# A change to a kernel

A Trainium2 kernel in raw Bass. Each change is traced through the code before it is run; then its result is given, and at the end why.

## The inputs

From the reference program:

~~~python
kernel_name = 'mk_gps_d1_gnn_r32_6d92fe'
~~~

The reference program's inputs, by name, type and shape:

~~~text
x: float32 [625, 1024]
src: int32 [10000]
dst: int32 [10000]
L0_gnn_W: float32 [4, 1024, 256]
L0_gnn_a_l: float32 [4, 256]
L0_gnn_a_r: float32 [4, 256]
L0_mix_w_qkv: float32 [1024, 3072]
L0_mix_w_o: float32 [1024, 1024]
L0_ffn_weight: float32 [1024, 1024]
L0_ffn_bias: float32 [1024]
~~~

## The kernel

This version passes the check below. Parts that the changes do not touch are left out, as marked.

~~~python
import concourse.bass as bass
from concourse import mybir
from contextlib import ExitStack
def gps_layer(nc, x, edges, a_lr, weights, ffn_weights, bias, out):
    f32, f32r, bf16 = mybir.dt.float32, mybir.dt.float32r, mybir.dt.bfloat16
    f16, i16, i32, fp8 = mybir.dt.float16, mybir.dt.int16, mybir.dt.int32, mybir.dt.float8e4
    ALU, ACT = mybir.AluOpType, mybir.ActivationFunctionType
    AX = mybir.AxisListType
    ds = bass.ds
    N, D = x.shape
    P = 125
    NT = N // P
    KT = D // 128
    HEADS, F = 4, 256
    CH = 512
    DK, PAIR = 64, 128
    NPAIR = D // PAIR
    HP = NPAIR // 2
# ... lines 19 to 22 left out
    SPART = (N + 2) // 3
# ... lines 24 to 27 left out
    TILES = UNITS * UT
# ... lines 29 to 41 left out
    SLOPE, LN_EPS, DEN_EPS = 0.2, 1e-5, 1e-6
    Z_CH, KV_CH = 2, 4
    N1 = N // 2 // 2 * 2
    HALVES = [(slice(0, N1), slice(0, N1)), (slice(N1 - N % 2, N), slice(N1, N))]
# ... lines 46 to 49 left out
    NU = D // CH * KT
    ctx = ExitStack()
    with ctx:
# ... lines 53 to 55 left out
        KVO, CNT, MSK, ELB, GAT = 150592, 154752, 161024, 167296, 172320
        PHI, TERN, TMP, FRAW, IOTA, END = 174752, 184992, 193184, 203424, 207520, 209472
        ctx.enter_context(nc.sbuf_tensor("arena", [128, END], mybir.dt.uint8))
        def at(name, shape, dtype, offset):
            return nc.alloc_sbuf_tensor_at(name, shape, dtype, offset=base + offset)
        def sb(name, shape, dtype=f32):
            return ctx.enter_context(nc.sbuf_tensor(name, shape, dtype))
# ... lines 63 to 65 left out
        z_parts = at("z_parts", [P, 4, NT, CH], f32r, AREA)
        z_hi, z_lo = [z_parts[:, 0], z_parts[:, 3]], [z_parts[:, 1], z_parts[:, 2]]
        k_sb = at("k_sb", [P, NT, CH], f32, AREA + 40960)
        v_sb = at("v_sb", [P, NT, HP, 2, DK + 1], f32, AREA + 51200)
# ... lines 70 to 85 left out
        route_c = at("route_c", [P, RSLOTS, BG, TILES, TWO], f16, AREA + 32256)
        HOME = AREA + 61696
        count_iota = at("count_iota", [128, SPART, TWO], f16, HOME)
        unit_col = at("unit_col", [P, UPAD], i32, HOME + 1696)
        slot_v = at("slot_v", [128, TILES], f16, HOME + 1920)
        slot_f = at("slot_f", [128, 2, TILES], f32, HOME + 2144)
        slot_d = at("slot_d", [128, TILES], f16, HOME + 3008)
        slot_s = at("slot_s", [128, TILES], f16, HOME + 3232)
        alr_first = at("alr_first", [P, 2, 2, F], f32, TERN)
        alr_late, alr_last = at("alr_late", [P, 3, F], f32, HOME), at("alr_last", [P, F], f32, IOTA + 928)
        alr = [[alr_first[:, i // 2, i % 2, :] for i in range(4)], [alr_late[:, i, :] for i in range(3)] + [alr_last[:]]]
        OH_AT = [o + 5376 * i for o in (AREA + 30720, CNT) for i in range(5)]
        onehot_d = [at(f"onehot_d{i}", [128, BG, P, TWO], f16, o) for i, o in enumerate(OH_AT)]
        onehot_s = [at(f"onehot_s{i}", [128, BG, SPART, TWO], f16, o + 2016) for i, o in enumerate(OH_AT)]
        wo_hi = at("wo_hi", [128, KT, D], f32r, AREA)
        wo_lo = at("wo_lo", [128, KT, D], f32r, AREA + 32768)
        w_raw = at("w_raw", [128, QUAD, CH], f32, RAW)
# ... lines 103 to 109 stand in the diff
        q_t = at("q_t", [128, NPAIR, N], f32, CNT)
        score = at("score", [P, 2, N], f32, GAT)
        exp_a = at("exp_a", [P, N], f32, GAT + 5024)
        exp_b = at("exp_b", [P, N], f32, GAT + 7552)
        prob = at("prob", [P, 2, N], f32, GAT + 10080)
        pt_hi = at("pt_hi", [P, NT, P], f32r, GAT + 15104)
        pt_lo = at("pt_lo", [P, NT, P], f32r, GAT + 17632)
        diag = at("diag", [P, 2, NT, P], f32, FRAW)
        junk = [at("junk", [P, ELS, F], f32, AREA + 30720 + 5 * 5376), at("junk_late", [P, ELS, F], f32, FRAW)]
        normed = at("normed", [P, NT, D], f32, RAW)
        norm_t = at("norm_t", [128, KT, N], f32, 20480)
        level = at("level", [128, 2, KT, P], f32, TMP)
        f_raw = at("f_raw", [128, 2, CH], f32, FRAW)
        above = at("above", [128, 2, CH], fp8, IOTA)
        bias_sb = at("bias_sb", [P, D], f32, PHI)
        quant_t = at("quant_t", [128, 2, KT, 128], bf16, PHI + 4096)
        tmp = at("tmp", [P, NT, CH], f32, TMP)
        rows = at("rows", [P, 2, D], f32, TMP)
        ident = sb("ident", [128, 128])
        ones = sb("ones", [128, 128])
        zeros = sb("zeros", [P, CH], f16)
# ... lines 131 to 134 left out
        sm = sb("sm", [P, UPS, 6])
        ssum = sb("ssum", [P, UPS])
        rsum = sb("rsum", [P, UPS])
        den = sb("den", [P, 2, 2 * NPAIR])
        amax = sb("amax", [P, NT])
        extremes = sb("extremes", [P, NT, 6])
        abs_sum = sb("abs_sum", [128, NU + 1])
        scales = sb("scales", [128, 8])
        ps = ctx.enter_context(nc.psum_tensor("ps", [128, 8, 512], f32))
        pt_ps = ps[:, 5:8, :].rearrange("p b (c q) -> p (b c) q", q=128)
        AGG = 7
        def sem(name):
            return ctx.enter_context(nc.semaphore(name))
        edges_in, alr_in, alr_late_in, bias_in = sem("edges_in"), sem("alr_in"), sem("alr_late_in"), sem("bias_in")
        act_hi_in = sem("act_hi_in")
        x_in = [sem(f"x_in{t}") for t in range(NT)]
        raw_in = [sem(f"raw_in{s}") for s in range(QUAD)]
        f_in = [sem(f"f_in{s}") for s in range(2)]
        consts = sem("consts")
        zeros_in = sem("zeros_in")
        kv_zero = sem("kv_zero")
        edge, masks, totals, ranked = sem("edge"), sem("masks"), sem("totals"), sem("ranked")
        routes, route_used = sem("routes"), sem("route_used")
        slots, cols_ready, count_out = sem("slots"), sem("cols_ready"), sem("count_out")
        oh_ready, oh_used = sem("oh_ready"), sem("oh_used")
        count_done = sem("count_done")
        bank_free = sem("bank_free")
        ln_s, ln_r, ln_std = sem("ln_s"), sem("ln_r"), sem("ln_std")
        row_mid, row_ready, row_t = sem("row_mid"), sem("row_ready"), sem("row_t")
        act_ready = sem("act_ready")
        up = sem("up")
        w_hi_ready, w_ready = sem("w_hi_ready"), sem("w_ready")
        w_lo_z = sem("w_lo_z")
        buckets_in = sem("buckets_in")
        w_used = sem("w_used")
        proj_done = sem("proj_done")
        z_hi_ready, z_used = sem("z_hi_ready"), sem("z_used")
        el = sem("el")
        diag_ready = sem("diag_ready")
        el_ps, el_free = sem("el_ps"), sem("el_free")
        st = sem("st")
# ... lines 176 to 181 left out
        q_done, q_min, q_exp, q_ready = sem("q_done"), sem("q_min"), sem("q_exp"), sem("q_ready")
        ones_v, kv_done, kv_free = sem("ones_v"), sem("kv_done"), sem("kv_free")
        f_abs, fscale, fs_ps = sem("f_abs"), sem("fscale"), sem("fs_ps")
        f_above, f_tern = sem("f_above"), sem("f_tern")
        num_done, at_den, at_rec, attn_ready = sem("num_done"), sem("at_den"), sem("at_rec"), sem("attn_ready")
        attn_t, attn_hi, attn_lo = sem("attn_t"), sem("attn_hi"), sem("attn_lo")
# ... lines 188 to 191 left out
        held, quant, quant_ready = sem("held"), sem("quant"), sem("quant_ready")
        biased, ffn_done, y_ready, stored = sem("biased"), sem("ffn_done"), sem("y_ready"), sem("stored")
        LNB = 11
        KEPT = 3
        PARTS = [(0, CH), (CH, D)]
        LAST_PARTS = [(0, CH), (CH, CH + CH // 2), (CH + CH // 2, D)]
        NUNIT = HEADS * NT
        UNIT_STEPS = [5, 6, 7, 9, 10, 11, 12, 13, 14, 15]
        PHI_UNIT = UNIT_STEPS.index(KT + 1)
        EL_STEP = 1
        def unit(u):
            return u // NT, u % NT
        def row_ps(t, b):
            return ps[:, (5, 3, 1)[t % 3] + b, :].rearrange("p (c q) -> p c q", q=128)[:, :, :P]
        def stream_q(i):
            return RQ + i if i < QUAD else RQ + QUAD + 2 * (i - QUAD) + 1
        def stream_o(i):
# ... lines 209 to 215 stand in the diff
            return 2 * (t % 2) + i
        def norm_bank(t, b):
            return ps[:, 4 + 2 * (t % 2) + b, :].rearrange("p (c q) -> p c q", q=128)[:, :, :P]
        def norm_part(t, b):
            return norm_t[:, 4 * b:4 * b + 4, t * P:(t + 1) * P] if t < KEPT else norm_bank(t, b)
        block = ctx.enter_context(nc.Block())
        @block.sync
        def _(sp):
            CUTS = [(0, P // 16 * 16), (P // 16 * 16, P)]
            for lo, hi in CUTS:
                sp.dma_start(edge_i[lo:hi, :, :], edges.rearrange("a (p t) -> p a t", p=P)[lo:hi, :, :])\
                  .then_inc(edges_in, 16)
            for t in range(NT):
                if t == NT - 1:
                    for s in range(QUAD):
                        sp.dma_start(w_raw[:, s, :], weights[s]).then_inc(raw_in[s], 16)
                for lo, hi in CUTS:
                    sp.dma_start(x_sb[lo:hi, t, :], x[t * P + lo:t * P + hi, :]).then_inc(x_in[t], 16)
            def load_quad(q, z=False):
                for s in range(QUAD):
# ... lines 236 to 239 left out
                    sp.dma_start(w_raw[:, s, :], weights[ds(q * QUAD + s, 1)].rearrange("a p n -> p (a n)"))\
# ... lines 241 to 243 left out
            for lo, hi in CUTS:
                sp.dma_start(alr_first[lo:hi].rearrange("p s a f -> p s (a f)"),
                             bass.AP(a_lr.tensor, 0, [[0, hi - lo], [D, 2], [1, CH]])).then_inc(alr_in, 16)
# ... lines 247 to 256 left out
            with sp.Fori(QA, NSTREAM // QUAD) as q:
                load_quad(q)
                for s in range(2):
                    u = q * 2 + (s + 2 - 2 * QA)
                    sp.wait_ge(f_tern, u - 1)
                    sp.dma_start(f_raw[:, s, :], ffn_weights[ds(u, 1)].rearrange("a p n -> p (a n)"))\
# ... lines 263 to 269 left out
            for t in range(NT):
                for i, (lo, hi) in enumerate(parts_of(t)):
                    sp.wait_ge(y_ready, 2 * t + i + 1)
                    for r0, r1 in CUTS:
                        sp.dma_start(out[t * P + r0:t * P + r1, lo:hi], x_sb[r0:r1, t, lo:hi]).then_inc(stored, 16)
            sp.wait_ge(stored, 2 * 16 * (2 * NT + 1))
        @block.gpsimd
        def _(pool):
            pool.memset(zeros[:], 0.0).then_inc(zeros_in, 1)
            pool.iota(count_iota[:], [[1, SPART], [0, TWO]], base=0, channel_multiplier=0,
                      allow_small_or_imprecise_dtypes=True).then_inc(consts, 1)
            pool.memset(ones[:], 1.0).then_inc(consts, 1)
            pool.memset(ones_h[:], 1.0).then_inc(consts, 1)
            pool.memset(ident[:], 0.0).then_inc(consts, 1)
            pool.wait_ge(consts, 4)
            pool.affine_select(out=ident[:], in_=ident[:], compare_op=ALU.not_equal, fill=1.0, base=0,
                               pattern=[[-1, 128]], channel_multiplier=1).then_inc(consts, 1)
            pool.affine_select(out=below[:], in_=ones_h[:], compare_op=ALU.is_gt, fill=0.0, base=0,
                               pattern=[[1, P]], channel_multiplier=-1).then_inc(consts, 1)
            def lo_unit(s, n):
                pool.wait_ge(w_hi_ready, n + 1)
                pool.tensor_tensor(w_lo[:, s, :], w_raw[:, s, :], w_hi[:, s, :].bitcast(f32),
# ... lines 292 to 298 stand in the diff
                for g in range(2 * KT):
                    if g in UNIT_STEPS:
                        pool.wait_ge(agg_free, j * UPS + (UNIT_STEPS.index(g) + 2))
                    lo_unit(g % QUAD, j * 2 * KT + (ZU + QUAD + g))
            def lo_q(i):
                pool.wait_ge(w_hi_ready, stream_q(i) + 1)
                pool.tensor_tensor(w_lo[:, i % QUAD, :], w_raw[:, stream_q(i) % QUAD, :],
                                   w_hi[:, i % QUAD, :].bitcast(f32), ALU.subtract).then_inc(w_ready, 1)
            def lo_o(i):
                c, k = i // KT, i % KT
                pool.wait_ge(w_hi_ready, stream_o(i) + 1)
                pool.tensor_tensor(wo_lo[:, k, c * CH:(c + 1) * CH], w_raw[:, stream_o(i) % QUAD, :],
                                   wo_hi[:, k, c * CH:(c + 1) * CH].bitcast(f32),
                                   ALU.subtract).then_inc(w_ready, 1)
            for i in range(NU):
                lo_o(i)
                if i + QUAD < NU:
                    lo_q(i + QUAD)
            pool.wait_ge(bias_in, 2 * 16)
            for t in range(NT):
# ... lines 319 to 321 left out
                for lo in range(0, D, D // 4):
                    sl = slice(lo, lo + D // 4)
                    pool.tensor_tensor(x_sb[:, t, sl], x_sb[:, t, sl], bias_sb[:, sl], ALU.add).then_inc(biased, 1)
        @block.scalar
        def _(act):
            def hi_unit(slot):
                act.activation(w_hi[:, slot, :], w_raw[:, slot, :], ACT.Copy).then_inc(w_hi_ready, 1)
            def row(t):
# ... lines 330 to 332 left out
                act.activation(rows[:, t % 2, :], x_sb[:, t, :], ACT.Identity, bias=ln[:, t, 8:9], scale=ln[:, t, 6:7])\
# ... lines 334 to 381 left out
            for k in range(KT - 1):
# ... lines 383 to 386 left out
                elif k in (QUAD, QUAD + 1):
                    abs_of(2 * k)
                    abs_of(2 * k + 1)
            for nt in range(NT):
                act.wait_ge(proj_done, nt + 1)
                act.wait_ge(z_used, nt + 1)
                act.activation(tmp[:, nt, :], ps[:P, nt, :], ACT.Copy).then_inc(bank_free, 1)
# ... lines 394 to 404 left out
            for nt in range(NT):
                act.wait_ge(proj_done, NT + (nt + 1))
                act.activation(z_late[:, nt, :], ps[:P, nt, :], ACT.Copy).then_inc(bank_free, 1)
            step_split(1, KT - 1, 4)
            act.wait_ge(count_done, 8)
            for nt in range(NT):
                act.activation(counts[:, nt, :2 * SPART], ps[:P, nt, :2 * SPART], ACT.Copy).then_inc(count_out, 1)
            for b in range(3):
                n = min(2, NT - 2 * b)
                act.activation(counts[:, 2 * b:2 * b + n, 2 * SPART:],
                               ps[:P, NT + b, :n * SPART].rearrange("p (n s) -> p n s", s=SPART)[:, :, :N - 2 * SPART],
                               ACT.Copy).then_inc(count_out, 1)
            act.dma_start(alr_late[:, :2, :], bass.AP(a_lr.tensor, CH, [[0, P], [F, 2], [1, F]])).then_inc(alr_late_in, 16)
            act.dma_start(alr_late[:, 2, :], bass.AP(a_lr.tensor, D + CH, [[0, P], [1, F]])).then_inc(alr_late_in, 16)
            split_z(1, z_late)
            def copy_k(j):
                for nt in range(NT):
                    act.wait_ge(proj_done, (j * 2 + Z_CH) * NT + (nt + 1))
                    act.wait_ge(k_ready, j * NT + (nt + 1))
                    act.activation(tmp[:, nt, :], ps[:P, nt, :], ACT.Copy).then_inc(bank_free, 1)
# ... lines 425 to 434 left out
            with act.Fori(0, 2) as j:
                for g in range(2 * KT):
# ... lines 437 to 451 left out
                    elif g == 2 * KT - 1:
                        for nt in range(NT):
# ... lines 454 to 456 left out
                            act.activation(v_sb[:, nt, :, :, 0:DK],
                                           ps[:P, nt, :].rearrange("p (r h f) -> p r h f", h=2, f=DK),
# ... lines 459 to 463 left out
            def hi_at(dst, pos):
                act.wait_ge(raw_in[pos % QUAD], 16 * (pos // QUAD + 1))
                act.activation(dst, w_raw[:, pos % QUAD, :], ACT.Copy).then_inc(w_hi_ready, 1)
# ... lines 467 to 473 left out
            def exp_q(r):
                for h, (_, kept) in enumerate(HALVES):
                    act.wait_ge(q_min, 2 * r + h + 1)
                    act.activation(q_t[:, r, kept], q_t[:, r, kept], ACT.Exp).then_inc(q_exp, 1)
            def attn_hi_part(t, b):
                act.wait_ge(attn_t, 2 * t + b + 1)
                act.activation(act_hi[:, 4 * b:4 * b + 4, t * P:(t + 1) * P],
                               ps[:, 4 + b, :].rearrange("p (c q) -> p c q", q=128)[:, :, :P],
# ... lines 482 to 484 left out
            for i in range(NU):
                hi_at(wo_hi[:, i % KT, i // KT * CH:(i // KT + 1) * CH], stream_o(i))
# ... lines 487 to 494 left out
            def second_rows(t):
                act.wait_ge(ln_b, LNB * t + LNB)
                for h in range(2):
                    half = slice(h * CH, (h + 1) * CH)
# ... lines 499 to 526 left out
        def _(dve):
            def rstd_step(i, c, signal, n, stride=1):
                if i > 0:
                    dve.wait_ge(signal, n + stride * (i - 1) + 1)
                if i == 0:
                    dve.reciprocal(c[:, 2:3], c[:, 1:2]).then_inc(signal, 1)
                elif i == 1:
                    dve.tensor_scalar(c[:, 3:4], c[:, 2:3], c[:, 0:1], c[:, 2:3],
                                      ALU.mult, ALU.mult).then_inc(signal, 1)
                elif i == 2:
# ... lines 537 to 540 left out
            def buckets():
# ... lines 542 to 561 left out
                dve.tensor_tensor(member.rearrange("p (b e) -> p b e", e=ET), bucket_iota[:],
                                  edge_c.rearrange("p (o e) -> p o e", o=1).broadcast_to([P, NB, ET]),
# ... lines 564 to 579 left out
            def places():
                before, total = ps[:P, 7, :NB], ps[:P, 7, NB:2 * NB]
# ... lines 582 to 596 left out
                dve.tensor_tensor(place[:], upto[:, 1:].rearrange("p (b e) -> p b e", e=ET),
                                  bucket[:, 6, :].rearrange("p (b o) -> p b o", o=1).broadcast_to([P, NB, ET]),
# ... lines 599 to 610 left out
            def unit_columns():
                u = [unit_t[:, i, :] for i in range(4)]
                dve.tensor_tensor(unit_b[:], bucket[:, 2, :].rearrange("p (o b) -> p o b", o=1).broadcast_to([P, UPAD, NB]),
                                  count_iota[:P, :UPAD, 0:1].broadcast_to([P, UPAD, NB]), ALU.is_le).then_inc(ranked, 1)
# ... lines 615 to 625 left out
            def route_onehots(i):
# ... lines 627 to 629 left out
                def of(t, n):
                    return t[:, BATCH * i:BATCH * (i + 1)].rearrange("p (g o t) -> p g o t", o=1, t=TWO).broadcast_to([P, BG, n, TWO])
                def counted(n):
                    return count_iota[:P, :n, :].rearrange("p (o n) t -> p o n t", o=1).broadcast_to([P, BG, n, TWO])
# ... lines 634 to 637 left out
            def decode():
                dve.wait_ge(route_used, NROUTE)
                dve.tensor_copy(slot_v[:], ps[:, 7, :TILES]).then_inc(slots, 1)
# ... lines 641 to 649 left out
            def count_onehots(i):
# ... lines 651 to 653 left out
                def of(t, n):
                    return t[:, BATCH * i:BATCH * i + TWO * g].rearrange("p (g o t) -> p g o t", o=1, t=TWO).broadcast_to([128, g, n, TWO])
                def counted(n):
                    return count_iota[:, :n, :].rearrange("p (o n) t -> p o n t", o=1).broadcast_to([128, g, n, TWO])
                dve.tensor_tensor(onehot_d[slot][:, :g], counted(P), of(slot_d, P), ALU.is_equal).then_inc(oh_ready, 1)
                dve.tensor_tensor(onehot_s[slot][:, :g], counted(SPART), of(slot_s, SPART), ALU.is_equal).then_inc(oh_ready, 1)
            def statistics(t):
                dve.wait_ge(x_in[t], 2 * 16)
                for h in range(2):
                    dve.bn_stats(bn[:, h, :], x_sb[:, t, h * CH:(h + 1) * CH]).then_inc(ln_s, 1)
# ... lines 664 to 674 left out
            def split_lo(t):
                for b in range(2):
                    sl = (slice(None), slice(4 * b, 4 * b + 4), slice(t * P, (t + 1) * P))
# ... lines 678 to 726 left out
            def z_dots(c, nt, heads=(0, 1)):
                src = (tmp, z_late)[c]
                for a in heads:
                    for side in range(2):
# ... lines 731 to 734 left out
                        dve.scalar_tensor_tensor(
                            out=junk[c][:, 2 * a + side, :], in0=src[:, nt, a * F:(a + 1) * F], scalar=1.0,
# ... lines 737 to 743 left out
            def diagonals(j):
                for a in range(2):
# ... lines 746 to 748 left out
                    dve.tensor_tensor(diag[:, a, :, :],
                                      ident[:P, :P].rearrange("p (a q) -> p a q", a=1).broadcast_to([P, NT, P]),
                                      elr[:, :, col:col + 1].broadcast_to([P, NT, P]), ALU.mult).then_inc(diag_ready, 1)
            def scale_of():
                dve.wait_ge(fs_ps, 1)
                dve.tensor_scalar(scales[:, 0:1], ps[:, 7, 0:1], 1.0 / (D * D), None, ALU.mult).then_inc(fscale, 1)
# ... lines 755 to 791 left out
            dve.memset(v_sb[:, :, :, :, DK:DK + 1], 1.0).then_inc(ones_v, 1)
# ... lines 793 to 800 left out
            def scores(u, j):
# ... lines 802 to 805 left out
                dve.tensor_scalar(er, elr[:, dt, ds(j * 2 + (HEADS + a), 1)], 0.0, None, ALU.add).then_inc(st, 1)
# ... lines 807 to 833 left out
            def add_gat(u, j):
# ... lines 835 to 838 left out
                dve.reciprocal(rsum[:, u:u + 1], rsum[:, u:u + 1]).then_inc(rs, 1)
                dve.wait_ge(rs, un * 2 + 2)
                dve.wait_ge(agg_done, un + 2)
                cols = ds(j * 2 * F + a * F, F)
                dve.scalar_tensor_tensor(x_sb[:, dt, cols], ps[:P, AGG, :F], rsum[:, u:u + 1],
                                         x_sb[:, dt, cols], ALU.mult, ALU.add).then_inc(agg_free, 1)
            for j in range(2):
# ... lines 846 to 856 left out
                for u in range(UPS):
                    if u == PHI_UNIT:
                        for nt in range(NT):
                            phi_min(j, nt)
                    take(u, j)
                    if u + 2 < UPS:
                        scores(u + 2, j)
                    if u + 1 < UPS:
                        probs(u + 1, j)
                    if PHI_UNIT <= u < PHI_UNIT + NT:
                        phi_end(j, u - PHI_UNIT)
                    elif j == 0:
                        nt, a = late.pop(0)
                        z_dots(1, nt, [a])
                    add_gat(u, j)
                if j == 0:
                    for nt, a in late:
                        z_dots(1, nt, [a])
                    dve.wait_ge(el, Z_CH * NT * ELS + 1)
# ... lines 876 to 888 stand in the diff
                if u >= 2:
                    dve.wait_ge(f_tern, u - 1)
                dve.tensor_scalar(above[:, b, :], f_raw[:, b, :], scales[:, 1:2], None, ALU.is_gt,
                                  saturate=False).then_inc(f_above, 1)
                dve.wait_ge(f_above, u + 1)
# ... lines 894 to 920 stand in the diff
                dve.tensor_tensor(act_lo[sl], ps[:, 4 + b, :].rearrange("p (c q) -> p c q", q=128)[:, :, :P],
                                  act_hi[sl].bitcast(f32), ALU.subtract).then_inc(attn_lo, 1)
            def q_ps(r, h):
                cols, kept = HALVES[h]
                return ps[:, 2 * (r % 2) + h, kept.start - cols.start:kept.stop - cols.start]
            for r in range(NPAIR):
# ... lines 927 to 935 stand in the diff
                                      ALU.min).then_inc(q_min, 1)
                for h, (_, kept) in enumerate(HALVES):
                    dve.wait_ge(q_exp, 2 * r + h + 1)
                    dve.scalar_tensor_tensor(q_t[:, r, kept], q_ps(r, h), 1.0,
                                             q_t[:, r, kept], ALU.add, ALU.max).then_inc(q_ready, 1)
                if r < NPAIR - 1:
                    ternary(2 * r)
                    ternary(2 * r + 1)
            def minimum(t, i):
                lo, hi = parts_of(t)[i]
                dve.tensor_reduce(extremes[:, t, 2 * i + 1:2 * i + 2], x_sb[:, t, lo:hi], axis=AX.X,
                                  op=ALU.min).then_inc(x1, 1)
            def second_ln(t):
                parts = parts_of(t)
                n, c = LNB * t, ln[:, t, :]
                piece = min(hi - lo for lo, hi in parts)
                for i, (lo, hi) in enumerate(parts):
                    p = 2 * t + i
                    dve.wait_ge(wo_done, p + 1)
                    dve.tensor_tensor_reduce(out=x_sb[:, t, lo:hi], in0=ps[:P, part_bank(t, i), :hi - lo],
# ... lines 956 to 959 left out
                    for at_ in range(lo, hi, piece):
                        last = dve.bn_stats(bn[:, at_ // piece, :], x_sb[:, t, at_:at_ + piece])
                        last.then_inc(x1 if at_ + piece == hi else ln_p, 1)
                    if i + 1 < len(parts):
                        minimum(t, i)
                np_ = len(parts)
# ... lines 966 to 974 left out
                dve.wait_ge(ln_std, NT + t + 1)
                rstd_step(0, c, ln_b, n + 3, 2)
                dve.wait_ge(x1, 3 * (2 * t + np_))
                dve.tensor_scalar(extremes[:, t, :2 * np_], extremes[:, t, :2 * np_], c[:, 7:8], None,
                                  ALU.add).then_inc(ln_b, 1)
                rstd_step(1, c, ln_b, n + 3, 2)
                dve.wait_ge(ln_b, n + 5)
                dve.tensor_reduce(c[:, 8:9], extremes[:, t, :2 * np_], axis=AX.X, op=ALU.max,
                                  apply_absolute_value=True).then_inc(ln_b, 1)
                rstd_step(2, c, ln_b, n + 3, 2)
                dve.wait_ge(ln_b, n + 8)
                rstd_step(3, c, ln_b, n + 3, 2)
                dve.wait_ge(ln_b, n + 9)
                if t == 0:
                    dve.tensor_tensor(amax[:, 0:1], c[:, 8:9], c[:, 6:7], ALU.mult).then_inc(ln_b, 1)
                else:
# ... lines 991 to 1001 stand in the diff
                        ternary(2 * NPAIR - 2 + t)
                second_ln(t)
            dve.wait_ge(gm_ps, 1)
            dve.reduce_max(scales[:, 6:7], ps[:, 3, :P], axis=AX.X).then_inc(gm, 1)
            dve.wait_ge(gm, 1)
            dve.reciprocal(scales[:, 4:5], scales[:, 6:7]).then_inc(gm, 1)
            dve.wait_ge(gm, 2)
            dve.tensor_scalar(scales[:, 7:8], scales[:, 4:5], 127.0, None, ALU.mult).then_inc(gm, 1)
            dve.wait_ge(gm, 3)
            def quantise(t):
                for step, b in [(0, 0), (1, 0), (0, 1), (1, 1)] if t == 0 else [(0, 0), (0, 1), (1, 0), (1, 1)]:
                    part = level[:, t % 2, 4 * b:4 * b + 4, :]
                    if step == 0:
                        if t < KEPT:
                            dve.wait_ge(norm_out, 2 * t + b + 1)
                        else:
                            dve.wait_ge(norm_ps, 2 * t + b + 1)
                        dve.tensor_scalar(part, norm_part(t, b), scales[:, 7:8], 127.0,
                                          ALU.mult, ALU.min).then_inc(held, 1)
                    else:
                        dve.wait_ge(held, 2 * t + b + 1)
                        dve.tensor_scalar(part, part, -128.0, MAGIC, ALU.max, ALU.add).then_inc(quant, 1)
            def finish(t):
                dve.wait_ge(biased, 4 * (t + 1))
                for i, (lo, hi) in enumerate(parts_of(t)):
                    dve.wait_ge(ffn_done, 2 * t + i + 1)
                    dve.scalar_tensor_tensor(x_sb[:, t, lo:hi], ps[:P, part_bank(t, i), :hi - lo],
# ... lines 1029 to 1043 left out
        def _(pe):
            def three_pass(dst, a, b, first, last):
                pe.matmul(dst, a[0], b[0], start=first, stop=False)
                pe.matmul(dst, a[0], b[1], start=False, stop=False)
                return pe.matmul(dst, a[1], b[0], start=False, stop=last)
            def keep_clock(n, bank=5):
                for _ in range(n):
                    pe.matmul(ps[:P, bank, :], zeros[:, :P], zeros[:], start=True, stop=True)
            def row_transposes(t):
                pe.wait_ge(row_ready, t + 1)
                for b in range(2):
                    if t >= 3:
                        pe.wait_ge(act_ready, 2 * (t - 3) + b + 1)
                    for c in range(4):
                        last = pe.transpose(row_ps(t, b)[:, c, :],
                                            rows[:, t % 2, (4 * b + c) * 128:(4 * b + c + 1) * 128], ident[:P, :P])
                    last.then_inc(row_t, 1)
            def route(i):
                slot = i % RSLOTS
                pe.wait_ge(routes, 3 * i + 3)
                for j in range(BATCH):
                    g, t = j // TWO, j % TWO
                    last = pe.matmul(ps[:, 7, :TILES], route_p[:, slot, g, :, t], route_c[:, slot, g, :, t],
                                     start=i == 0 and j == 0, stop=i == NROUTE - 1 and j == BATCH - 1)
                last.then_inc(route_used, 1)
# ... lines 1069 to 1076 left out
            def first_steps(nt):
# ... lines 1078 to 1080 left out
                rws = slice(nt * P, (nt + 1) * P)
                for k in range(QUAD):
                    last = three_pass(ps[:P, nt, :], (act_hi[:, k, rws], act_lo[:, k, rws]),
                                      (w_hi[:, k, :], w_lo[:, k, :]), k == 0, False)
                    if nt == NT - 1:
                        last.then_inc(w_used, 1)
# ... lines 1087 to 1092 left out
            pe.matmul(ps[:P, 7, :NB], below[:], row_tot[:], start=True, stop=True)
            pe.matmul(ps[:P, 7, NB:2 * NB], ones_h[:], row_tot[:], start=True, stop=True).then_inc(totals, 1)
            for nt in range(2, NT):
                first_steps(nt)
            def step(ci, k, unit_no, slot):
# ... lines 1098 to 1101 left out
                for nt in range(NT):
# ... lines 1103 to 1106 left out
                    rws = slice(nt * P, (nt + 1) * P)
                    last = three_pass(ps[:P, nt, :], (act_hi[:, k, rws], act_lo[:, k, rws]),
                                      (w_hi[:, slot, :], w_lo[:, slot, :]), k == 0, k == KT - 1)
                    if k == KT - 1:
                        last.then_inc(proj_done, 1)
                if k < KT - 1:
                    last.then_inc(w_used, 1)
# ... lines 1114 to 1118 left out
            for k in range(KT):
# ... lines 1120 to 1123 left out
                elif k == 1:
                    pe.wait_ge(cols_ready, 1)
                elif k == KT - 2:
                    pe.wait_ge(fscale, 1)
                    pe.wait_ge(slots, 1)
                    pe.matmul(ps[:, 7, 0:1], ones[:], abs_sum[:, NU:NU + 1], start=True, stop=True).then_inc(fs_ps, 1)
                if k > 0:
                    unit_at += load_units(k - 1)
            flat = ps[:P].rearrange("p b n -> p (b n)")
            for b in (5, 6, 7, 0, 1, 2, 3, 4):
                if b == 7:
                    pe.wait_ge(fscale, 2)
                elif b < NT:
                    pe.wait_ge(bank_free, NT + b + 1)
                pe.matmul(ps[:P, b, :2 * SPART], zeros[:, :P], zeros[:, :2 * SPART], start=True, stop=False)
            for u in range(UNITS):
                if u % ULOAD == 0 and u // ULOAD >= KT - 1:
                    unit_at += load_units(u // ULOAD)
                for i in range(u * UT, (u + 1) * UT):
# ... lines 1143 to 1145 left out
                    last = pe.matmul(flat[:, ds(unit_at[u], SPART)], onehot_d[slot][:, g, :, t], onehot_s[slot][:, g, :, t],
                                     start=False, stop=False)
                    if i % BATCH == BATCH - 1:
                        last.then_inc(oh_used, 1)
                unit_at[u] = None
            for b in range(8):
                pe.matmul(ps[:P, b, :2], zeros[:, :P], zeros[:, :2], start=False, stop=True).then_inc(count_done, 1)
            pe.sem_inc(kv_done, 1)
            pe.sem_inc(agg_done, 1)
            pe.sem_inc(agg_free, 1)
            pe.sem_inc(kv_free, 1)
            with pe.Fori(0, 2) as j:
                for g in range(2 * KT):
                    u = UNIT_STEPS.index(g) if g in UNIT_STEPS else None
                    if u is not None:
                        a, dt = unit(u)
                        un = j * UPS + u
                        pe.wait_ge(pr, un * 2 + 3)
                        for s in range(NT):
                            last = pe.transpose(pt_ps[:P, s, :P], prob[:, u % 2, s * P:(s + 1) * P], ident[:P, :P])
                        last.then_inc(pt_done, 1)
                    ci = j * 2 + (Z_CH + g // KT)
                    step(ci, g % KT, ci * KT + (g % KT + 1), g % QUAD)
                    if g == EL_STEP:
                        pe.wait_ge(count_out, 8)
# ... lines 1171 to 1177 stand in the diff
                            for s in range(NT):
                                last = pe.matmul(pt_ps[:P, a * NT + s, :P], ones[:P, :P], diag[:, a, s, :],
                                                 start=True, stop=True)
                            last.then_inc(el_ps, 1)
                    if u is not None:
                        pe.wait_ge(pt_ready, un + 1)
                        pe.wait_ge(agg_free, un + 1)
                        for s in range(NT):
                            high, low = [z_parts[:, i, s, a * F:(a + 1) * F].rearrange("p o f -> p (o f)")
                                         for i in (ds(j * 3, 1), ds(j + 1, 1))]
                            last = three_pass(ps[:P, AGG, :F], (pt_hi[:, s, :], pt_lo[:, s, :]),
                                              (high, low), s == 0, s == NT - 1)
                        last.then_inc(agg_done, 1)
                pe.wait_ge(bank_free, (j * 2 + (Z_CH + 1)) * NT + NT)
                pe.wait_ge(k_ready, j * NT + 2 * NT)
                for b in range(2):
                    for r in range(2):
                        pr_ = 2 * b + r
                        for nt in range(NT):
                            for h in range(2):
                                col = pr_ * PAIR + h * DK
                                last = pe.matmul(ps[h * DK:(h + 1) * DK, 5 + b, r * (DK + 1):(r + 1) * (DK + 1)],
# ... lines 1200 to 1221 stand in the diff
                    last = pe.transpose(ps[:, 4 + b, c * 128:c * 128 + P],
                                        rows[:, t % 2, (4 * b + c) * 128:(4 * b + c + 1) * 128], ident[:P, :P])
                last.then_inc(attn_t, 1)
            for i in range(NU):
                r, slot = i // 2, i % QUAD
                pe.wait_ge(w_ready, stream_q(i) + 1)
                for c in range(4):
                    k = 4 * (i % 2) + c
                    blk = slice(c * 128, (c + 1) * 128)
                    for h, (cols, _) in enumerate(HALVES):
                        if k == 0 and r >= 2:
                            pe.wait_ge(q_ready, 2 * (r - 2) + h + 1)
                        last = three_pass(ps[:, 2 * (r % 2) + h, :cols.stop - cols.start],
                                          (w_hi[:, slot, blk], w_lo[:, slot, blk]),
                                          (act_hi[:, k, cols], act_lo[:, k, cols]), k == 0, k == KT - 1)
                        if k == KT - 1:
                            last.then_inc(q_done, 1)
# ... lines 1239 to 1245 stand in the diff
                    numerator(0, 1)
                elif i == 14:
                    attn_transposes(0, 0)
            def product(t, i, k0, k1):
                lo, hi = parts_of(t)[i]
                for k in range(k0, k1):
                    if t == 0:
                        pe.wait_ge(w_ready, stream_o(lo // CH * KT + k) + 1)
                    if k % 4 == 0:
                        pe.wait_ge(attn_lo, 2 * t + k // 4 + 1)
                    if k == 0:
                        if t < 2:
                            pe.wait_ge(q_ready, 2 * NPAIR - 2 + 2 * t)
                        else:
                            pe.wait_ge(x1, 3 * (2 * (t - 2) + i % 2) + 1 if i < 2 else 3 * 2 * (t - 1) + 1)
                    rws = slice(t * P, (t + 1) * P)
                    last = three_pass(ps[:P, part_bank(t, i), :hi - lo], (act_hi[:, k, rws], act_lo[:, k, rws]),
                                      (wo_hi[:, k, lo:hi], wo_lo[:, k, lo:hi]), k == 0, k == KT - 1)
                if k1 == KT:
                    last.then_inc(wo_done, 1)
            H, T2 = KT // 2, KT - 2
            product(0, 0, 0, 2)
            numerator(0, 2)
            product(0, 0, 2, H)
# ... lines 1270 to 1278 stand in the diff
            attn_transposes(1, 1)
# ... lines 1280 to 1287 stand in the diff
                    for b in range(2):
                        attn_transposes(t + 1, b)
                product(t, 1, H, KT)
            product(NT - 1, 2, 0, KT)
            def norm_transposes(t):
                for b in range(2):
                    pe.wait_ge(normed_in, 2 * t + b + 1)
                    if t >= 2:
                        pe.wait_ge(norm_out, 2 * (t - 2) + b + 1)
                    for c in range(4):
                        last = pe.transpose(norm_bank(t, b)[:, c, :],
                                            normed[:, t, (4 * b + c) * 128:(4 * b + c + 1) * 128], ident[:P, :P])
                    last.then_inc(norm_ps, 1)
            norm_transposes(0)
            norm_transposes(1)
            pe.wait_ge(x1, 3 * 2 * (NT - 1) + 1)
            keep_clock(6, 0)
            pe.wait_ge(ln_b, LNB * NT - 1)
            pe.matmul(ps[:, 3, :P], amax[:, NT - 1:NT].broadcast_to([P, 128]), ident[:P, :P],
# ... lines 1307 to 1310 left out
            def ffn(t, i, k0, k1):
# ... lines 1312 to 1314 left out
                for k in range(k0, k1):
                    if k % H == 0:
                        pe.wait_ge(quant_ready, 2 * t + k // H + 1)
                    last = pe.matmul(ps[:P, part_bank(t, i), :hi - lo], quant_t[:, t % 2, k, :P],
                                     tern[:, k, lo:hi], start=k == 0, stop=k == KT - 1)
                if k1 == KT:
                    last.then_inc(ffn_done, 1)
# ... lines 1322 to 1334 left out
def _units(w):
    rows, cols = w.shape
    return w.reshape(rows // 128, 128, cols // 512, 512).transpose(2, 0, 1, 3).reshape(-1, 128, 512)
def _lay_out(src, dst, W, a_l, a_r, w_qkv, w_o, weight):
# ... lines 1339 to 1347 left out
    for i in range(len(o)):
        mixed.append(o[i:i + 1])
        if i + first < len(q):
            mixed.append(q[i + first:i + first + 1])
    weights = np.concatenate([z, k[:h], v[:h], k[h:], v[h:], *mixed])
    return {
        "edges": np.stack([src, dst]),
# ... lines 1355 to 1358 left out
def kernel(x, src, dst, L0_gnn_W, L0_gnn_a_l, L0_gnn_a_r, L0_mix_w_qkv, L0_mix_w_o, L0_ffn_weight, L0_ffn_bias):
# ... lines 1360 to 1363 left out
    arrays.update(_lay_out(*(np.asarray(a) for a in (src, dst, L0_gnn_W, L0_gnn_a_l, L0_gnn_a_r,
# ... lines 1365 to 1374 left out
~~~

## The check

Each version is built for the chip and then run in the instruction-level simulator with its race detector on. The run must end, and the outputs must be finite and agree with the reference within bounds. A version can fail by a data race, a semaphore race, a deadlock, NaN or inf, wrong values, a read of memory that it has not written, or a refusal by the build. The simulator fills memory that was never written with NaN and refuses most reads of bytes that still belong to an earlier tile. The race detector takes semaphore waits and drains, with what follows from them, as order. Queue order serves between TensorE's matmuls and transposes, except in the row-tile case below; on another engine it does not order a compute instruction's write after an earlier compute instruction's read, whatever the distance. It also counts as data races, when nothing orders them, two engines on one PSUM bank and 32-partition quadrant, reads included; two matmuls from different row tiles of one tiling mode into one bank and quadrant; and two Pool instructions in which different Q7 cores both read or both write the same 16 partitions, the cores being counted from each operand's start partition. A wait on an engine's compute instruction covers its earlier compute instructions. Most reads of SBUF or PSUM bytes last written under another tensor's name are refused, padding included.

## Change 1, to the kernel above

~~~diff
--- before.py
+++ after.py
@@ -103,7 +103,8 @@
         w_hi = at("w_hi", [128, QUAD, CH], f32r, WHI)
         w_lo = at("w_lo", [128, QUAD, CH], f32r, WLO)
         tern = at("tern", [128, KT, D], fp8, TERN)
-        kv_blocks = at("kv_blocks", [128, NPAIR, PAIR + 2], f32, KVO)
+        kv_heads = at("kv_heads", [128, NPAIR, DK + 1], f32, KVO)
+        kv_last = at("kv_last", [128, 2 * (DK + 1)], f32, KVO + 2112)
         counts = at("counts", [P, NT, N], i16, CNT)
         no_edge = at("no_edge", [P, NT, N], bf16, MSK)
         el_rows = at("el_rows", [P, 2, N], f32, ELB)
@@ -209,7 +210,14 @@
             return RQ + QUAD + 2 * i if i < NU - QUAD else RQ + NU + i
         NSTREAM = RQ + 2 * NU
         EARLY = RQ + QUAD
-        PB = [3, 3, 2]
+        CHUNKS = [(0, 3), (3, 6), (6, NPAIR)]
+        IN_BANK = CH // (DK + 1)
+        def chunk_of(t, b):
+            return CHUNKS[b] if t == 0 else (0, NPAIR)
+        def chunks(t):
+            return 0 if t == 0 else len(CHUNKS) - 1 + t
+        def attn_ops(t):
+            return 0 if t == 0 else 2 * len(CHUNKS) + 1 + 3 * (t - 1)
         def parts_of(t):
             return LAST_PARTS if t == NT - 1 else PARTS
         def part_bank(t, i):
@@ -292,7 +300,7 @@
                                    ALU.subtract).then_inc(w_ready, 1)
             for s in range(QUAD):
                 lo_unit(s, s)
-            pool.memset(kv_blocks[:], 0.0).then_inc(kv_zero, 1)
+            pool.memset(kv_last[:], 0.0).then_inc(kv_zero, 1)
             pool.wait_ge(w_lo_z, ZU)
             pool.sem_inc(w_ready, ZU)
             with pool.Fori(0, 2) as j:
@@ -876,13 +884,14 @@
                     diagonals(1)
                 for b in range(2):
                     dve.wait_ge(kv_done, j * 2 + (b + 2))
-                    dve.wait_ge(kv_zero, 1)
-                    for h in range(2):
-                        rws = slice(h * DK, (h + 1) * DK)
-                        src = ps[rws, 5 + b, :2 * (DK + 1)].rearrange("p (r f) -> p r f", f=DK + 1)
-                        dst = kv_blocks[rws, ds(j * HP + 2 * b, 2), :]
-                        dve.tensor_copy(dst[:, :, h * DK:(h + 1) * DK], src[:, :, :DK]).then_inc(kv_free, 1)
-                        dve.tensor_copy(dst[:, :, PAIR + h:PAIR + h + 1], src[:, :, DK:DK + 1]).then_inc(kv_free, 1)
+                    dve.tensor_copy(kv_heads[:, ds(j * HP + 2 * b, 2), :],
+                                    ps[:, 5 + b, :2 * (DK + 1)].rearrange("p (r f) -> p r f", f=DK + 1)).then_inc(kv_free, 1)
+                    if j * HP + 2 * b + 2 == NPAIR:
+                        dve.wait_ge(kv_zero, 1)
+                        for h in range(2):
+                            rws = slice(h * DK, (h + 1) * DK)
+                            dve.tensor_copy(kv_last[rws, h * (DK + 1):(h + 1) * (DK + 1)],
+                                            ps[rws, 5 + b, DK + 1:2 * (DK + 1)]).then_inc(kv_free, 1)
             def ternary(u):
                 b, c, k = u % 2, u // KT, u % KT
                 dve.wait_ge(f_in[b], 16 * ((NU + u) // 2 + 1))
@@ -894,27 +903,28 @@
                 dve.scalar_tensor_tensor(tern[:, k, c * CH:(c + 1) * CH], f_raw[:, b, :], scales[:, 2:3],
                                          above[:, b, :], ALU.is_lt, ALU.subtract,
                                          saturate=False).then_inc(f_tern, 1)
-            def attention(t, parts):
-                for b in parts:
-                    dve.wait_ge(num_done, 3 * t + b + 1)
-                    src, dv = num_of(b), den_of(t, b)
-                    dve.tensor_scalar(dv, src[:, :, PAIR:PAIR + 2], DEN_EPS, None, ALU.add).then_inc(at_den, 1)
-                for b in parts:
-                    dve.wait_ge(at_den, 3 * t + b + 1)
-                    dve.reciprocal(den_of(t, b), den_of(t, b)).then_inc(at_rec, 1)
-                for b in parts:
-                    dve.wait_ge(at_rec, 3 * t + b + 1)
-                    if t >= 2 and b == 0:
-                        dve.wait_ge(attn_t, 2 * (t - 1))
-                    src, dv, n = num_of(b), den_of(t, b), PB[b]
-                    dst = rows[:, t % 2, 3 * b * PAIR:(3 * b + n) * PAIR].rearrange("p (r f) -> p r f", f=PAIR)
-                    for h in range(2):
-                        dve.tensor_tensor(dst[:, :, h * DK:(h + 1) * DK], src[:, :, h * DK:(h + 1) * DK],
-                                          dv[:, :, h:h + 1].broadcast_to([P, n, DK]), ALU.mult).then_inc(attn_ready, 1)
-            def num_of(b):
-                return ps[:P, 7 - b, :PB[b] * (PAIR + 2)].rearrange("p (r f) -> p r f", f=PAIR + 2)
-            def den_of(t, b):
-                return den[:, t % 2, 6 * b:6 * b + 2 * PB[b]].rearrange("p (r h) -> p r h", h=2)
+            def attention(t, b=0):
+                r0, r1 = chunk_of(t, b)
+                held = den[:, t % 2, :].rearrange("p (r h) -> p r h", h=2)
+                dst = rows[:, t % 2, :].rearrange("p (r h f) -> p r h f", h=2, f=DK)
+                pieces = []
+                for h in range(2):
+                    n = min(r1, IN_BANK) - r0
+                    src = ps[:P, 7 - h, r0 * (DK + 1):(r0 + n) * (DK + 1)].rearrange("p (r f) -> p r f", f=DK + 1)
+                    pieces.append((src, held[:, r0:r0 + n, h:h + 1], dst[:, r0:r0 + n, h, :], n))
+                if r1 > IN_BANK:
+                    src = ps[:P, 5, :2 * (DK + 1)].rearrange("p (h f) -> p h f", f=DK + 1)
+                    pieces.append((src, held[:, IN_BANK, :].rearrange("p (h o) -> p h o", o=1), dst[:, IN_BANK, :, :], 2))
+                dve.wait_ge(num_done, chunks(t) + b + 1)
+                for src, dv, _, _ in pieces:
+                    dve.tensor_scalar(dv, src[:, :, DK:DK + 1], DEN_EPS, None, ALU.add).then_inc(at_den, 1)
+                dve.wait_ge(at_den, attn_ops(t) + 2 * b + len(pieces))
+                dve.reciprocal(held[:, r0:r1, :], held[:, r0:r1, :]).then_inc(at_rec, 1)
+                dve.wait_ge(at_rec, chunks(t) + b + 1)
+                if t >= 2:
+                    dve.wait_ge(attn_t, 2 * (t - 1))
+                for src, dv, to, n in pieces:
+                    dve.tensor_tensor(to, src[:, :, :DK], dv.broadcast_to([P, n, DK]), ALU.mult).then_inc(attn_ready, 1)
             def attn_split(t, b):
                 dve.wait_ge(attn_hi, 2 * t + b + 1)
                 sl = (slice(None), slice(4 * b, 4 * b + 4), slice(t * P, (t + 1) * P))
@@ -927,9 +937,9 @@
                 if r == NPAIR - 1:
                     attn_split(0, 0)
                 if r == 4:
-                    attention(0, [0])
+                    attention(0, 0)
                 elif r == 6:
-                    attention(0, [1])
+                    attention(0, 1)
                 for h, (_, kept) in enumerate(HALVES):
                     dve.wait_ge(q_done, 2 * r + h + 1)
                     dve.tensor_scalar(q_t[:, r, kept], q_ps(r, h), 0.0, None,
@@ -991,11 +1001,11 @@
                     dve.scalar_tensor_tensor(amax[:, t:t + 1], c[:, 8:9], c[:, 6:7], amax[:, t - 1:t],
                                              ALU.mult, ALU.max).then_inc(ln_b, 1)
                 dve.tensor_scalar(c[:, 9:10], c[:, 7:8], c[:, 6:7], None, ALU.mult).then_inc(ln_b, 1)
-            attention(0, [2])
+            attention(0, 2)
             attn_split(0, 1)
             for t in range(NT):
                 if t + 1 < NT:
-                    attention(t + 1, range(3))
+                    attention(t + 1)
                     attn_split(t + 1, 0)
                     attn_split(t + 1, 1)
                     if t < 2:
@@ -1171,7 +1181,7 @@
                         for a in range(2):
                             pe.wait_ge(diag_ready, j * 2 + (a + 1))
                             if a == 0:
-                                pe.wait_ge(kv_free, j * 8 + 1)
+                                pe.wait_ge(kv_free, j * 2 + 1)
                             else:
                                 pe.wait_ge(agg_free, j * UPS + 1)
                                 pe.wait_ge(fscale, 2)
@@ -1200,22 +1210,27 @@
                                                  k_sb[:, nt, col:col + DK], v_sb[:, nt, pr_, h, :],
                                                  start=nt == 0, stop=nt == NT - 1)
                     last.then_inc(kv_done, 1)
-            def numerator(t, b):
-                if t > 0 and b < 2:
-                    pe.wait_ge(attn_ready, 6 * t)
-                elif t > 0:
+            def numerator(t, b=0):
+                def head(r, h):
+                    return pe.matmul(ps[:P, 7 - h, r * (DK + 1):(r + 1) * (DK + 1)], q_t[h * DK:(h + 1) * DK, r, t * P:(t + 1) * P],
+                                     kv_heads[h * DK:(h + 1) * DK, r, :], start=True, stop=True)
+                r0, r1 = chunk_of(t, b)
+                if t > 0:
+                    pe.wait_ge(attn_ready, attn_ops(t))
                     pe.wait_ge(attn_lo, 2 * t)
-                for r in range(3 * b, 3 * b + PB[b]):
-                    if t == 0:
-                        pe.wait_ge(q_ready, 2 * r + 1)
-                    elif t == 1 and r == 0:
-                        pe.wait_ge(q_ready, 2 * NPAIR)
-                    i = r - 3 * b
-                    last = pe.matmul(ps[:P, 7 - b, i * (PAIR + 2):(i + 1) * (PAIR + 2)],
-                                     q_t[:, r, t * P:(t + 1) * P], kv_blocks[:, r, :], start=True, stop=True)
+                if t == 0:
+                    pe.wait_ge(q_ready, 2 * (r1 - 1) + 1)
+                elif t == 1:
+                    pe.wait_ge(q_ready, 2 * NPAIR)
+                for r in range(r0, min(r1, IN_BANK)):
+                    head(r, 0)
+                    last = head(r, 1)
+                if r1 > IN_BANK:
+                    last = pe.matmul(ps[:P, 5, :2 * (DK + 1)], q_t[:, IN_BANK, t * P:(t + 1) * P], kv_last[:],
+                                     start=True, stop=True)
                 last.then_inc(num_done, 1)
             def attn_transposes(t, b):
-                pe.wait_ge(attn_ready, 6 * t + 4 + 2 * b)
+                pe.wait_ge(attn_ready, attn_ops(t) + (4 if t == 0 else 2) if b == 0 else attn_ops(t + 1))
                 if t > 0:
                     pe.wait_ge(attn_lo, 2 * t - 1 + b)
                 for c in range(4):
@@ -1239,7 +1254,7 @@
                 if i % 2 == 0:
                     last.then_inc(w_used, 1)
                 if i == 8:
-                    pe.wait_ge(kv_free, 2 * 8 + 1)
+                    pe.wait_ge(kv_free, 2 * 2 + 2 + 1)
                     pe.wait_ge(agg_free, NUNIT + 1)
                     numerator(0, 0)
                 elif i == 12:
@@ -1270,9 +1285,7 @@
             product(0, 1, 0, 2)
             attn_transposes(0, 1)
             product(0, 1, 2, H)
-            numerator(1, 0)
-            numerator(1, 1)
-            numerator(1, 2)
+            numerator(1)
             product(0, 0, H, KT)
             product(0, 1, H, T2)
             attn_transposes(1, 0)
@@ -1280,8 +1293,7 @@
             product(0, 1, T2, KT)
             for t in range(1, NT):
                 if t + 1 < NT:
-                    for b in range(3):
-                        numerator(t + 1, b)
+                    numerator(t + 1)
                 product(t, 0, 0, KT)
                 product(t, 1, 0, H)
                 if t + 1 < NT:
~~~

### Trace

1. Hunks in order, with N=625, D=1024, P=125, NT=5, KT=8, NPAIR=8, HP=4, DK=64.
 - Arena: `kv_blocks` becomes `kv_heads` [128,8,65] at KVO and `kv_last` [128,130] at KVO+2112.
 - Helpers: `PB` goes. `CHUNKS`, `IN_BANK`, `chunk_of`, `chunks`, `attn_ops` arrive.
 - Pool: the memset covers `kv_last` only, still `kv_zero`.
 - DVE kv copy: one copy per bank 5+b, plus two into `kv_last` for the last pair; `kv_free` counts change.
 - `attention`: banks 7, 6, 5; semaphores `num_done`, `at_den`, `at_rec`, `attn_ready`, `attn_t`; calls use new arguments.
 - PE: `kv_free` waits, `numerator`, the `attn_transposes` wait, the calls.

2. Space. `kv_heads` takes 8·65·4 = 2080 bytes, ending below +2112. `kv_last` takes 520, ending at +2632. The old tensor took 4160 and ended exactly at CNT (154752). Both new ones lie inside it, apart from each other.

3. Are all bytes written under the new names? The copy `kv_heads[:, ds(j * HP + 2 * b, 2), :]` covers pairs 0-1, 2-3, 4-5, 6-7 over 128 partitions and all 65 columns. Its PSUM source is filled by kv matmuls at output partitions `h * DK:(h + 1) * DK`, both halves. `kv_last` is zeroed whole. After `dve.wait_ge(kv_zero, 1)`, rows 0-63 get columns 0-64 and rows 64-127 get columns 65-129. The off-diagonal blocks stay zero, which the 128-row matmul for pair 7 needs.

4. `kv_free` by hand. `pe.sem_inc(kv_free, 1)` gives 1. At j=0 the condition `j * HP + 2 * b + 2 == NPAIR` is false for 2 and 4, so the count is 3. At j=1, b=0 gives 4, and b=1 gives 5, then 6 and 7. The waits: `j * 2 + 1` is 1 and 3, and `2 * 2 + 2 + 1` is 7. All match. The wait at 7 also carries Pool's memset to PE through DVE's `kv_zero` wait. No printed unchanged line waits on `kv_free`; left-out ones cannot be judged.

5. Columns. `IN_BANK` = 512//65 = 7. Heads r=0..6 reach column 455, inside one bank. Pair 7 takes 130 columns of bank 5.

6. Row tiles. `head(r, 0)` contracts partitions 0-63 into bank 7, `head(r, 1)` partitions 64-127 into bank 6. Do two row tiles of one mode share a bank? `7 - h` keeps every row-0 product in bank 7 and every row-64 product in bank 6. The bank 5 product uses all 128 rows. Both operands of a head start at the same partition, 0 or 64, the row positions the Trainium skill gives for packing small matmuls (TensorE: Matmul & The Clock Gate). `num_done` sits on the last matmul only; the same page says matmuls complete in program order, and a wait covers earlier instructions.

7. Each head is a single `start=True, stop=True` matmul. A later start in bank 7 clears bits, not data, as the Trainium skill states for `first_mm` (PSUM — Partial Sum Buffer). Nothing accumulates there across heads, so earlier columns survive.

8. Earlier users. `numerator(0, 0)` at i==8 now writes bank 6 too, where chunk 0 used bank 7 alone. DVE's kv reads of bank 6 are closed by `kv_free` 7. Bank 7's aggregate reads are closed by `agg_free` NUNIT+1. The probability transposes in bank 6 were waited through `pt_ready`.

9. Chunks of t=0 now share banks 7 and 6. Can PE write chunk 1 while DVE reads chunk 0? `numerator(0, 1)` waits `q_ready` 2·5+1 = 11, the r=5, h=0 increment. DVE runs `attention(0, 0)` at r==4, before it, so that wait covers its reads. `numerator(0, 2)` waits for 15, the r=7, h=0 increment; `attention(0, 1)` runs at r==6. Ordered again, although `t > 0` skips the `attn_ready` wait.

10. Progress there. At i==8 the need is `q_ready` 5, already required as r=4 began. At i==12, 11 needs `q_done` 11 and 12 from i=11, issued earlier; `attention(0, 0)` needs `num_done` 1 from i==8. `attention(0, 1)` needs `num_done` 2 from i==12, whose own wait finishes in DVE's r=5 trip. At i==14 `attn_transposes(0, 0)` wants `attn_ready` 4, met by two chunks of two pieces. No cycle.

11. Counts. For t=0 the pieces are 2, 2, 3. The `at_den` waits are 0+0+2=2, 0+2+2=4, 0+4+3=7. `attn_ops(1)` = 7, `attn_ops(2)` = 10, `attn_ops(4)` = 16. For t=1 the `at_den` wait is 7+3 = 10, correct. `chunks`: 0, then 3, 4, 5, 6; `num_done` and `at_rec` waits are 1, 2, 3, 4, 5, 6, 7, one increment each. The conditional in `attn_transposes` parses as (`attn_ops(t)` + 4 or 2) for b=0 and `attn_ops(t + 1)` for b=1.

12. Shapes. Chunk (6,8): n=1, `src` [125,1,65], `held[:, 6:7, h:h + 1]`, target [125,1,64]. Last piece: [125,2,65], [125,2,1], target `dst[:, 7, :, :]` [125,2,64]. For t≥1, n=7. Each multiply has one PSUM input. The local `held` shadows the semaphore only inside `attention`; `quantise` still sees the semaphore.

13. Transposes against the last piece. For t≥1, b=0 goes at `attn_ops(t) + 2`, after both seven-pair pieces, columns 0-895. It reads columns 0-511 while the third piece may write 896-1023. It writes bank 4, while DVE reads bank 5. For b=1, bank 5 is overwritten only after all three pieces are counted.

14. Reuse of banks 7, 6, 5. `numerator(t)` waits `attn_ready` at `attn_ops(t)`, all pieces of t-1, and `attn_lo` 2t, the splits from banks 4 and 5, which themselves follow `attn_hi`. For t=4: 16 and 8. `q_ready` 16 before t=1 holds for later t as well. `numerator(2)` needs `attn_lo` 4; DVE does `attn_split(1, 1)` before `second_ln(0)`, so nothing loops back.

15. DVE write after read: `den[:, t % 2]` is rewritten at t+2. Its `num_done` wait follows PE's wait for `attn_ops(t + 2)`, past the multiplies of t. `rows` are guarded by `attn_t` 2(t-1), both transposes of t-2. In-place `reciprocal` waits `at_den`, and the multiplies wait `at_rec`.

16. Later users of banks 4-7 are the norm transposes, behind `normed_in`; the producer of that signal is in left-out lines.

17. Weighing: counts, shapes, bytes and row tiles all close. The riskiest new access is `numerator(0, 1)` writing banks 7 and 6, which DVE read for chunk 0; `pe.wait_ge(q_ready, 2 * (r1 - 1) + 1)` closes it, since that DVE increment stands after `attention(0, 0)`. What remains is a hidden wait on an old count or a builder rule on fp32 row tiles. The forecast is a pass.

Verdict before the run: it passes the check (chance of passing: 83 in 100).

### Result

The version passed the check. It also gave the right result on a Trainium2 chip.

## Why change 1 passed

A near version failed with a data race:

~~~text
PsumBankConflict: PSUM bank conflict (core 0): PE WRITE(ps) and the earlier PE WRITE(ps) both use PSUM bank 5, partitions 0-31, and nothing orders them: the earlier instruction is PE instruction #1880 and engine PE is only synchronized with PE instructions through #1873. PSUM collision: two Tensor Engine matmuls from different row tiles (stationary operands at SBUF partitions 64 and 0, tiling mode 64x128) write the same PSUM bank quadrant (partitions 0-124 and 0-124) without ordering. The PE array runs different row tiles of one tiling mode concurrently; on trn2 this is NRT error 1004 (PSUM_COLLISION) at 4 or more fp32 columns per matmul and silently wrong sums at 1-2 columns.
[cut]
~~~

From that version to this one (the hunks that bear on the fault; 2 others are left out):

~~~diff
--- before.py
+++ after.py
@@ -105,4 +105,5 @@
         tern = at("tern", [128, KT, D], fp8, TERN)
         kv_heads = at("kv_heads", [128, NPAIR, DK + 1], f32, KVO)
+        kv_last = at("kv_last", [128, 2 * (DK + 1)], f32, KVO + 2112)
         counts = at("counts", [P, NT, N], i16, CNT)
         no_edge = at("no_edge", [P, NT, N], bf16, MSK)
@@ -299,4 +301,5 @@
             for s in range(QUAD):
                 lo_unit(s, s)
+            pool.memset(kv_last[:], 0.0).then_inc(kv_zero, 1)
             pool.wait_ge(w_lo_z, ZU)
             pool.sem_inc(w_ready, ZU)
@@ -884,4 +887,10 @@
                     dve.tensor_copy(kv_heads[:, ds(j * HP + 2 * b, 2), :],
                                     ps[:, 5 + b, :2 * (DK + 1)].rearrange("p (r f) -> p r f", f=DK + 1)).then_inc(kv_free, 1)
+                    if j * HP + 2 * b + 2 == NPAIR:
+                        dve.wait_ge(kv_zero, 1)
+                        for h in range(2):
+                            rws = slice(h * DK, (h + 1) * DK)
+                            dve.tensor_copy(kv_last[rws, h * (DK + 1):(h + 1) * (DK + 1)],
+                                            ps[rws, 5 + b, DK + 1:2 * (DK + 1)]).then_inc(kv_free, 1)
             def ternary(u):
                 b, c, k = u % 2, u // KT, u % KT
@@ -1204,7 +1213,5 @@
             def numerator(t, b=0):
                 def head(r, h):
-                    dst = ps[:P, 7 - h, r * (DK + 1):(r + 1) * (DK + 1)] if r < IN_BANK else \
-                        ps[:P, 5, h * (DK + 1):(h + 1) * (DK + 1)]
-                    return pe.matmul(dst, q_t[h * DK:(h + 1) * DK, r, t * P:(t + 1) * P],
+                    return pe.matmul(ps[:P, 7 - h, r * (DK + 1):(r + 1) * (DK + 1)], q_t[h * DK:(h + 1) * DK, r, t * P:(t + 1) * P],
                                      kv_heads[h * DK:(h + 1) * DK, r, :], start=True, stop=True)
                 r0, r1 = chunk_of(t, b)
@@ -1216,11 +1223,10 @@
                 elif t == 1:
                     pe.wait_ge(q_ready, 2 * NPAIR)
-                shift = 1 if r1 > IN_BANK else 0
-                if shift:
-                    head(r1 - 1, 1)
-                for r in range(r0, r1):
-                    last = head(r, 0)
-                    if r < r1 - shift:
-                        last = head(r, 1)
+                for r in range(r0, min(r1, IN_BANK)):
+                    head(r, 0)
+                    last = head(r, 1)
+                if r1 > IN_BANK:
+                    last = pe.matmul(ps[:P, 5, :2 * (DK + 1)], q_t[:, IN_BANK, t * P:(t + 1) * P], kv_last[:],
+                                     start=True, stop=True)
                 last.then_inc(num_done, 1)
             def attn_transposes(t, b):
~~~

The easiest place to break is pair 7, whose two heads both land in bank 5. A head matmul contracts only 64 partitions, so `head(r, 0)` and `head(r, 1)` are different row tiles. For pairs 0 to 6, `7 - h` gives each row tile its own bank.

Pair 7 is instead one matmul, `q_t[:, IN_BANK, t * P:(t + 1) * P], kv_last[:]`. It contracts all 128 partitions, so bank 5 gets one write and no second row tile. The memset of `kv_last` and the two copies that fill its diagonal blocks make that product equal to the two separate heads.

The near version sent both heads of pair 7 to `ps[:P, 5, h * (DK + 1):(h + 1) * (DK + 1)]`, issuing `head(r1 - 1, 1)` first and `head(r, 0)` for that pair last. The message reports this: stationary operands at partitions 64 and 0, mode 64x128, bank 5, and PE synchronized with itself only through #1873 while the earlier write is #1880. Disjoint columns and matmuls in between gave no order.

The deciding rule stands in the task's check, the message, and the Trainium skill (PSUM — Partial Sum Buffer): row tiles of one mode may not write one bank and quadrant unordered.

The trace in hindsight. The forecast was right. Step 6 decided it: it asks whether two row tiles share a bank and closes that with `7 - h` and the 128-row product in bank 5. Step 3 supports it by showing that `kv_last` is fully written with zero off-diagonal blocks.

Recounting `kv_free` (7), `attn_ops` (7, 10, 16), the byte ends and the `q_ready` waits 11 and 15 gives the same values; 

Step 17 calls `numerator(0, 1)` the riskiest access. That hazard is real and closed, but the near run failed at the row tiles of step 6. The pass settles step 17's doubts about a hidden wait on an old count and about a builder rule on fp32 row tiles. Step 16 rested on left-out lines.

To carry over. When a full-array matmul is split into matmuls on partitions 0-63 and 64-127, list the PSUM bank of every product, the overflow pair included. Two row tiles of one tiling mode in one bank and quadrant need a real order; disjoint columns or matmuls issued between them do not give it.
